# A change to a kernel

A Trainium2 kernel in Tile. Each change is traced through the code before it is run; then its result is given, and at the end why.

## The inputs

The reference program's inputs, by name, type and shape:

~~~text
x: float32 [4, 1024, 256]
ctx_1024: float32 [4, 77, 256]
mask_BxS2_bk0: bool [4, 77]
L0_attn_Wq: float32 [128, 256]
L0_attn_bq: float32 [128]
L0_attn_Wk: float32 [128, 256]
L0_attn_bk: float32 [128]
L0_attn_Wv: float32 [128, 256]
L0_attn_bv: float32 [128]
L0_attn_Wo: float32 [256, 128]
L0_attn_bo: float32 [256]
L0_xattn_w_q: float32 [256, 256]
L0_xattn_b_q: float32 [256]
L0_xattn_w_kv: float32 [256, 512]
L0_xattn_b_kv: float32 [512]
L0_xattn_w_out: float32 [256, 256]
L0_xattn_b_out: float32 [256]
L0_ffn_ln_g: float32 [256]
L0_ffn_ln_b: float32 [256]
L0_ffn_w1: float32 [1024, 256]
L0_ffn_w2: float32 [256, 1024]
L1_attn_Wq: float32 [256, 256]
L1_attn_bq: float32 [256]
L1_attn_Wk: float32 [256, 256]
L1_attn_bk: float32 [256]
L1_attn_Wv: float32 [256, 256]
L1_attn_bv: float32 [256]
L1_attn_Wo: float32 [256, 256]
L1_attn_bo: float32 [256]
L1_attn_conv_w: float32 [16, 16, 3]
L1_attn_conv_b: float32 [16]
L1_xattn_ln_x_g: float32 [256]
L1_xattn_ln_x_b: float32 [256]
L1_xattn_ln_l_g: float32 [256]
L1_xattn_ln_l_b: float32 [256]
L1_xattn_q_gamma: float32 [64]
L1_xattn_k_gamma: float32 [64]
L1_xattn_W_q: float32 [256, 256]
L1_xattn_W_kv: float32 [256, 512]
L1_xattn_W_out: float32 [256, 256]
L1_xattn_b_out: float32 [256]
L1_ffn_gate_w: float32 [8, 256]
L1_ffn_w_gate: float32 [8, 256, 352]
L1_ffn_w_up: float32 [8, 256, 352]
L1_ffn_w_down: float32 [8, 352, 256]
L1_ffn_sw_gate: float32 [256, 704]
L1_ffn_sw_up: float32 [256, 704]
L1_ffn_sw_down: float32 [704, 256]
~~~

## The kernel

This version passes the check below. Parts that the changes do not touch are left out, as marked.

~~~python
# ... lines 1 to 4 stand in the diff
from concourse import bass_isa, mybir
from concourse.masks import make_identity
F32 = mybir.dt.float32
BF16 = mybir.dt.bfloat16
I32 = mybir.dt.int32
U8 = mybir.dt.uint8
AF = mybir.ActivationFunctionType
ALU = mybir.AluOpType
AX = mybir.AxisListType
PSUM = bass.MemoryType.PSUM
P = 128
B, S, D = 4, 1024, 256
Z = 77
NTB = S // P
NT = B * NTB
# ... lines 20 to 22 left out
class Net:
# ... lines 24 to 39 left out
    def load(self, pool, name, shape, pattern=None, **sizes):
        t = pool.tile(shape, self.ins[name].dtype, name=f"w_{name}")
        src = self.ins[name]
        self.nc.sync.dma_start(t, src.rearrange(pattern, **sizes) if pattern else src)
        return t
# ... lines 45 to 54 left out
    def stats(self, pool, src, tag):
        nc = self.nc
        n = src.shape[1]
# ... lines 58 to 63 left out
    def normalize(self, dst, src, mv, r):
        for t in range(src.shape[1]):
# ... lines 66 to 68 left out
    def transposed(self, dst, src, ps):
        nc = self.nc
        for t in range(0, src.shape[1], 2):
            pt = ps.tile([P, 2, 2, P], F32, name="pt")
            for c in range(2):
                for k in range(2):
                    nc.tensor.transpose(
                        pt[:, c, k, :], src[:, t + k, c * P : (c + 1) * P], self.ident
                    )
            out = dst[:, :, t * P : (t + 2) * P]
            self.copy(out, pt.rearrange("p c k q -> p c (k q)"))
# ... lines 80 to 86 left out
    def normalized_t(self, b, pool, ps):
        mv, r = self.stats(pool, self.X[b], "x")
        xn = pool.tile([P, NTB, D], F32, name="xn")
        self.normalize(xn, self.X[b], mv, r)
        xnT = pool.tile([P, 2, S], F32, name="xnT")
        self.transposed(xnT, xn, ps)
        return xnT
    def add_row(self, b, row):
        self.nc.gpsimd.tensor_tensor(
            self.X[b], self.X[b], row.unsqueeze(1).to_broadcast([P, NTB, D]), ALU.add
        )
def l0_attn(net):
    tc, nc = net.tc, net.nc
    with ExitStack() as ctx:
        w = ctx.enter_context(tc.tile_pool(name="w1", bufs=1))
        p2 = ctx.enter_context(tc.tile_pool(name="p1_2", bufs=2))
        p3 = ctx.enter_context(tc.tile_pool(name="p1_3", bufs=3))
        ps_s = ctx.enter_context(tc.tile_pool(name="ps1_s", bufs=2, space=PSUM))
        ps_t = ctx.enter_context(tc.tile_pool(name="ps1_t", bufs=2, space=PSUM))
        ps_o = ctx.enter_context(tc.tile_pool(name="ps1_o", bufs=2, space=PSUM))
        wq, wk, wv = (
            net.load(w, f"L0_attn_W{n}T", [P, 2, P], "(c p) h -> p c h", p=P) for n in "qkv"
        )
        wo = net.load(w, "L0_attn_WoT", [P, D])
        bq = net.load(w, "L0_attn_bq", [P, 1])
        bk = net.load(w, "L0_attn_bk", [P, 1])
        bv = net.load_row(w, "L0_attn_bv", P)
        bo = net.load_row(w, "L0_attn_bo", D)
        causal = net.load(w, "c_causal", [P, P])
        scale = float(np.float32(P) ** np.float32(-0.5))
        for b in range(B):
            xnT = net.normalized_t(b, p2, ps_t)
            net.add_row(b, bo)
            qT = p2.tile([P, S], F32, name="qT")
            kT = p2.tile([P, S], F32, name="kT")
            for wt, bias, dst in ((wq, bq, qT), (wk, bk, kT)):
                for n in range(2):
                    cols = bass.ts(n, 512)
                    po = ps_o.tile([P, 512], F32, name="po")
                    for c in range(2):
                        nc.tensor.matmul(
                            po, wt[:, c, :], xnT[:, c, cols], start=(c == 0), stop=(c == 1)
                        )
                    nc.scalar.activation(dst[:, cols], po, AF.Identity, bias=bias)
            v = p2.tile([P, NTB, P], F32, name="v")
            for g in range(2):
                po = ps_o.tile([P, 4, P], F32, name="po")
                for t in range(4):
                    for c in range(2):
                        nc.tensor.matmul(
                            po[:, t, :], xnT[:, c, bass.ts(4 * g + t, P)], wv[:, c, :],
                            start=(c == 0), stop=(c == 1),
                        )
                nc.vector.tensor_tensor(
                    v[:, 4 * g : 4 * g + 4, :], po, bv.unsqueeze(1).to_broadcast([P, 4, P]), ALU.add
                )
            aT = p2.tile([P, S], F32, name="aT")
            rinv = p2.tile([P, NTB], F32, name="rinv")
            for i in range(NTB):
                n = (i + 1) * P
                sc = ps_s.tile([P, S], F32, name="sc")
# ... lines 148 to 157 left out
                pr = p3.tile([P, S], F32, name="pr")
# ... lines 159 to 162 left out
                for j in range(0, i + 1, 4):
                    m = min(4, i + 1 - j)
                    pt = ps_t.tile([P, 4, P], F32, name="pt")
# ... lines 166 to 168 left out
                po = ps_o.tile([P, 512], F32, name="po")
                for j in range(i + 1):
                    nc.tensor.matmul(
                        po[:, :P], v[:, j, :], prT[:, j, :], start=(j == 0), stop=(j == i)
                    )
                net.copy(aT[:, bass.ts(i, P)], po[:, :P])
                py = ps_o.tile([P, 512], F32, name="po")
# ... lines 176 to 180 left out
def l0_xattn(net):
    tc, nc = net.tc, net.nc
    H, dh, R = 16, 16, 4
    with ExitStack() as ctx:
        w = ctx.enter_context(tc.tile_pool(name="w2", bufs=1))
        p1 = ctx.enter_context(tc.tile_pool(name="p2_1", bufs=1))
        p2 = ctx.enter_context(tc.tile_pool(name="p2_2", bufs=2))
        ps_s = ctx.enter_context(tc.tile_pool(name="ps2_s", bufs=2, space=PSUM))
        ps_t = ctx.enter_context(tc.tile_pool(name="ps2_t", bufs=4, space=PSUM))
        wq = net.load(w, "L0_xattn_w_q", [P, 2, D], "(c p) f -> p c f", p=P)
        wkv = net.load(w, "L0_xattn_w_kv", [P, 2, 2 * D], "(c p) f -> p c f", p=P)
        bq = net.load(w, "L0_xattn_b_q", [P, 2])
        bk = net.load(w, "L0_xattn_b_k", [P, 2])
        bv = net.load_row(w, "L0_xattn_b_v", D)
        bo = net.load_row(w, "L0_xattn_b_out", D)
        ctxT = net.load(w, "ctxT", [P, 2, B, Z], "(c p) b z -> p c b z", p=P)
        pair = net.load(w, "c_pair", [P, 2])
        triu = net.load(w, "c_triu", [P, Z])
        sel = net.load(w, "c_sel", [P, 4, Z])
        wo = w.tile([P, 2, D], F32, name="wo")
        rows = net.ins["L0_xattn_w_out"].rearrange("(c r t d) f -> t r d c f", c=2, r=R, t=2)
        for t in range(2):
            for r in range(R):
                at = (t * R + r) * dh
                nc.sync.dma_start(wo[at : at + dh], rows[t, r])
# ... lines 206 to 208 left out
        for c in range(2):
            pt = ps_t.tile([P, 512], F32, name="pt")
# ... lines 211 to 222 left out
        for b in range(B):
            pt = ps_t.tile([P, 512], F32, name="pt")
# ... lines 225 to 236 left out
        def prologue(b):
            qT = p2.tile([P, 2, S], F32, name="qT", bufs=3)
            qTs[b] = qT
            xn = p1.tile([P, NTB, D], F32, name="xn")
            xnT = p1.tile([P, 2, S], F32, name="xnT")
            mv, r = net.stats(p2, net.X[b], "x")
            yield
            def normal(k):
                t = slice(2 * k, 2 * k + 2)
                net.normalize(xn[:, t, :], net.X[b][:, t, :], mv[:, t, :], r[:, t])
            def turn(k):
                t = slice(2 * k, 2 * k + 2)
                net.transposed(xnT[:, :, 2 * k * P : (2 * k + 2) * P], xn[:, t, :], ps_t)
            def query(n, c):
                pt = ps_t.tile([P, 512], F32, name="pt")
                for d in range(2):
                    nc.tensor.matmul(
                        pt, wq[:, d, bass.ts(c, P)], xnT[:, d, bass.ts(n, 512)],
                        start=(d == 0), stop=(d == 1),
                    )
                nc.scalar.activation(
                    qT[:, c, bass.ts(n, 512)], pt, AF.Identity, bias=bq[:, c : c + 1]
                )
            normal(0)
            normal(1)
            yield
            turn(0)
            normal(2)
            yield
            turn(1)
            normal(3)
            net.add_row(b, bo)
            yield
            turn(2)
            query(0, 0)
            yield
            turn(3)
            query(0, 1)
            yield
            query(1, 0)
            yield
            query(1, 1)
        def maxima(u, t, neg):
            b, n = divmod(u, 2)
# ... lines 281 to 283 left out
            for a in range(2):
                sc = ps_s.tile([P, 2, 512], F32, name="sc")
                scs.append(sc)
            for c in range(2):
                for r in range(R):
                    at = slice(32 * r, 32 * r + 32)
                    nc.tensor.matmul(
                        scs[r // 2][:, r % 2, 2 * c * Z : (2 * c + 2) * Z], qT[at, c, q : q + P],
                        kb[at, b, c].rearrange("p t z -> p (t z)"), start=True, stop=True,
                    )
            for a, sc in enumerate(scs):
                s4 = sc[:, :, : 4 * Z].rearrange("p r (j z) -> p r j z", z=Z)
                if q < Z:
                    for r in range(2):
                        nc.vector.tensor_tensor(
                            s4[:, r], s4[:, r], triu.unsqueeze(1).to_broadcast([P, 4, Z]),
# ... lines 300 to 304 left out
            def turned():
                pt = ps_t.tile([P, 512], F32, name="pt")
# ... lines 307 to 309 left out
        def exponentials(u, j, neg):
            b, n = divmod(u, 2)
            c, t = divmod(j, 2)
            cols = bass.ts(n, 512)
            pr = p2.tile([P, R, 512], F32, name="pr")
            scs = [ps_s.tile([P, 2, 512], F32, name="sc") for _ in range(2)]
            for k in range(2):
                for r in range(R):
                    at = slice(32 * r, 32 * r + 32)
                    lhs = kb[at, b, c, t, :] if k == 0 else sel[at, j, :]
                    rhs = qTs[b][at, c, cols] if k == 0 else neg[at, :]
# ... lines 321 to 331 left out
        def weigh(u, j, pr, oT):
            b = u // 2
            c, t = divmod(j, 2)
            po = ps_t.tile([P, 512], F32, name="pt")
            for r in range(R):
                nc.tensor.matmul(
                    po[32 * r : 32 * r + 32, :], v[:Z, b, 8 * c + 2 * r + t, :], pr[:Z, r, :],
                    start=True, stop=True,
                )
            nc.scalar.copy(oT[:, j, :], po)
        def outcome(u, t, oT):
            b, n = divmod(u, 2)
            pt = ps_t.tile([P, 512], F32, name="pt")
# ... lines 345 to 350 left out
            nc.vector.tensor_tensor(
                o.rearrange("p (h d) -> p h d", h=H), p16[:, :, :dh],
                rinv.unsqueeze(2).to_broadcast([P, H, dh]), ALU.mult,
            )
            yield
            pt = ps_t.tile([P, 512], F32, name="pt")
# ... lines 357 to 360 left out
            yield
            py = ps_t.tile([P, 512], F32, name="pt")
# ... lines 363 to 368 left out
        def piece():
            while ahead:
                try:
                    return next(ahead[0])
                except StopIteration:
                    ahead.pop(0)
        with tc.manual_schedule(engines={mybir.EngineType.PE}):
            ahead.append(prologue(0))
# ... lines 377 to 380 left out
            for u in range(-1, U + 2):
                if u % 2 and (u + 1) // 2 + 1 < B:
                    ahead.append(prologue((u + 1) // 2 + 1))
# ... lines 384 to 388 left out
                for s in range(4):
                    turned = maxima(u + 1, s, following) if u + 1 < U else None
                    if weighing:
                        weigh(*weighing.pop())
                    part = outcome(*done.pop(0)) if done else iter(())
                    next(part, None)
                    if 0 <= u < U:
                        weighing.append((u, s, exponentials(u, s, neg), oT))
                    if turned:
                        turned()
                    next(part, None)
                    piece()
                    next(part, None)
# ... lines 402 to 406 left out
class Quantile:
    def __init__(self, net, n, pool, ps, tag):
        nc = net.nc
        self.net, self.n, self.pool, self.ps, self.tag = net, n, pool, ps, tag
        at = np.float32(1.0 - 0.005) * np.float32(n - 1)
        self.lo, hi = int(np.floor(at)), int(np.ceil(at))
        self.w_hi = np.float32(at - np.floor(at))
        self.w_lo = np.float32(1.0) - self.w_hi
# ... lines 415 to 419 left out
    def search(self, chunks, eighth=None):
# ... lines 421 to 428 left out
        for bit in range(30, -1, -1):
# ... lines 430 to 440 left out
            count = pool.tile([P, 1], F32, name=f"count_{tag}", bufs=2)
            nc.vector.tensor_reduce(count, pc, AX.X, ALU.add)
            keep = pool.tile([P, 1], I32, name=f"keep_{tag}", bufs=2)
# ... lines 444 to 510 left out
    nc.vector.tensor_reduce(part, flat, AX.X, ALU.add, apply_absolute_value=True)
# ... lines 512 to 520 left out
def l0_ffn(net):
# ... lines 522 to 524 left out
    with ExitStack() as ctx:
        keep = ctx.enter_context(tc.tile_pool(name="k3", bufs=1))
        ps = ctx.enter_context(tc.tile_pool(name="ps3", bufs=1, space=PSUM))
        hqT = keep.tile([P, 2, B * S], BF16, name="hqT")
        c1 = keep.tile([P, 1], F32, name="c1")
        with ExitStack() as inner:
            pool = inner.enter_context(tc.tile_pool(name="p3a", bufs=1))
            ps_t = inner.enter_context(tc.tile_pool(name="ps3_t", bufs=2, space=PSUM))
# ... lines 533 to 619 left out
        ps_o = ctx.enter_context(tc.tile_pool(name="ps3_o", bufs=2, space=PSUM))
        for n in range(NG):
# ... lines 622 to 626 left out
            for k in range(4):
                po = ps_o.tile([P, D], F32, name="po")
# ... lines 629 to 646 left out
def l1_attn(net):
# ... lines 648 to 651 left out
    with ExitStack() as ctx:
        w = ctx.enter_context(tc.tile_pool(name="w4", bufs=1))
        p1 = ctx.enter_context(tc.tile_pool(name="p4_1", bufs=1))
        p2 = ctx.enter_context(tc.tile_pool(name="p4_2", bufs=2))
        ps_s = ctx.enter_context(tc.tile_pool(name="ps4_s", bufs=3, space=PSUM))
        ps_t = ctx.enter_context(tc.tile_pool(name="ps4_t", bufs=1, space=PSUM))
        ps_o = ctx.enter_context(tc.tile_pool(name="ps4_o", bufs=1, space=PSUM))
# ... lines 659 to 684 left out
        def keys(b):
            xn = p1.tile([P, NTB, D], F32, name="xn")
            net.normalize(xn, net.X[b], mv[:, b], r[:, b * NTB : (b + 1) * NTB])
            xnT = p1.tile([P, 2, S], F32, name="xnT")
# ... lines 689 to 721 left out
        def queries_of(xnT):
            qT = p1.tile([P, 2, S], F32, name="qT")
            for c in range(2):
                sc = ps_s.tile([P, 2, 512], F32, name="sc")
                for n in range(2):
                    for d in range(2):
                        nc.tensor.matmul(
                            sc[:, n, :], wq[:, d, bass.ts(c, P)], xnT[:, d, bass.ts(n, 512)],
                            start=(d == 0), stop=(d == 1),
                        )
                nc.vector.tensor_scalar(
                    qT[:, c, :], sc.rearrange("p n q -> p (n q)"), bq[:, c : c + 1],
                    1.0 / np.sqrt(dh), ALU.add, ALU.mult,
                )
            return qT
        def values(xnT):
            for t in range(0, NTB, 4):
                sc = ps_s.tile([P, 4, D], F32, name="sc")
                for k in range(4):
                    for d in range(2):
                        nc.tensor.matmul(
                            sc[:, k, :], xnT[:, d, bass.ts(t + k, P)], wv[:, d, :],
# ... lines 744 to 750 left out
        def unit(qT, km, h, queries, n, tops):
# ... lines 752 to 764 left out
            nc.vector.tensor_tensor(
                pr, sc, top.unsqueeze(1).to_broadcast([P, KT, Q2]), ALU.subtract
# ... lines 767 to 771 left out
        def weigh(po, prs, g, n):
            for j in range(KT):
                for e in range(4):
                    nc.tensor.matmul(
                        po[32 * e : 32 * e + 32, n, :], v[:, n * KT + j, 4 * g + e, :],
                        prs[e][:, j, :], start=(j == 0), stop=(j == KT - 1),
                    )
        def together(po, tops, out):
# ... lines 780 to 785 left out
            nc.vector.tensor_tensor(fs, po, fs, ALU.mult)
# ... lines 787 to 792 left out
            nc.vector.tensor_tensor(
                df.rearrange("p (j r) -> p j r", r=32), o4,
                rs.unsqueeze(2).to_broadcast([P, Q2 // 32, 32]), ALU.mult,
            )
            nc.vector.transpose(out, df)
        def project_out(b, oT):
            for i in range(NTB):
                py = ps_t.tile([P, 2, 2, P], F32, name="pt").rearrange("p a b q -> p (a b q)")
# ... lines 801 to 807 left out
        with tc.manual_schedule(engines={mybir.EngineType.PE}):
            xnT, kT = keys(0)
            kms = mixed(kT, 0)
            for b in range(B):
                qT = queries_of(xnT)
                tasks.run()
                values(xnT)
                oT = p1.tile([P, G, S], F32, name="oT")
                for g in range(G):
                    for i in range(0, NTB, 2):
                        if g == G - 1 and i == NTB - 2 and b < B - 1:
                            xnT, kT = keys(b + 1)
                        queries = bass.ts(i // 2, Q2)
                        po = ps_o.tile([P, 2, Q2], F32, name="po")
                        tops = p2.tile([P, 2, Q2], F32, name="tops")
                        for n in range(2):
                            prs = []
                            for h in range(4 * g, 4 * g + 4):
                                tasks.tick()
                                prs.append(unit(qT, kms[h, n], h, queries, n, tops))
                            tasks.add(2, lambda po=po, prs=prs, g=g, n=n: weigh(po, prs, g, n))
                        tasks.add(2, lambda po=po, tops=tops, out=oT[:, g, queries]: together(po, tops, out))
# ... lines 830 to 835 left out
def l1_xattn(net, then=None):
    tc, nc = net.tc, net.nc
    H, dh = 4, 64
    NK = S + Z
    with ExitStack() as ctx:
        w = ctx.enter_context(tc.tile_pool(name="w5", bufs=1))
        p1 = ctx.enter_context(tc.tile_pool(name="p5_1", bufs=1))
        p2 = ctx.enter_context(tc.tile_pool(name="p5_2", bufs=2))
        ps_s = ctx.enter_context(tc.tile_pool(name="ps5_s", bufs=1, space=PSUM))
        ps_t = ctx.enter_context(tc.tile_pool(name="ps5_t", bufs=2, space=PSUM))
        ps_o = ctx.enter_context(tc.tile_pool(name="ps5_o", bufs=1, space=PSUM))
        wq = net.load(w, "L1_xattn_W_q", [P, 2, D], "(c p) f -> p c f", p=P)
        wkv = net.load(w, "L1_xattn_W_kv", [P, 2, 2 * D], "(c p) f -> p c f", p=P)
        wo = net.load(w, "L1_xattn_W_out", [P, 2, D], "(c p) f -> p c f", p=P)
        bo = net.load_row(w, "L1_xattn_b_out", D)
        xg = net.load_row(w, "L1_xattn_ln_x_g", D)
# ... lines 852 to 854 left out
        gq = net.load(w, "L1_xattn_q_gamma", [P, 1])
        gk = net.load(w, "L1_xattn_k_gamma", [P, 1])
        nc.vector.tensor_scalar(gq, gq, float(dh) ** -0.5, None, ALU.mult)
        c = net.load(w, "ctx", [Z, B, D], "b z d -> z b d")
        m8 = net.load(w, "mask", [1, B * Z // 4]).bitcast(U8)
# ... lines 860 to 878 left out
        nc.vector.tensor_tensor(c, c, xg[:Z].unsqueeze(1).to_broadcast([Z, B, D]), ALU.mult)
        nc.vector.tensor_tensor(c, c, xb[:Z].unsqueeze(1).to_broadcast([Z, B, D]), ALU.add)
        cT = w.tile([P, 2, B, P], F32, name="cT")
        for d in range(2):
            pt = ps_t.tile([P, 4, P], F32, name="pt")
# ... lines 884 to 886 left out
        def rms(t, n, rows, tag):
            sq = p1.tile([P, NTB, D], F32, name="yT")[:, :n, :]
            nc.gpsimd.tensor_tensor(sq[:rows], t, t, ALU.mult)
            r = p1.tile([P, n, H], F32, name=f"ss_{tag}")
# ... lines 891 to 897 left out
            nc.vector.tensor_tensor(t4, t4, flat.unsqueeze(2).to_broadcast([rows, n * H, dh]), ALU.mult)
        def prologue(b, got):
            mv, r = net.stats(p2, net.X[b], "x")
            y = p1.tile([P, NTB, D], F32, name="y")
# ... lines 902 to 905 left out
            nc.gpsimd.tensor_tensor(y, y, lg.unsqueeze(1).to_broadcast([P, NTB, D]), ALU.mult)
            nc.gpsimd.tensor_tensor(y, y, lb.unsqueeze(1).to_broadcast([P, NTB, D]), ALU.add)
            for _ in range(4):
                yield
            yT = p1.tile([P, 2, S], F32, name="yT")
            for t in range(0, NTB, 2):
                if t % 4 == 0:
                    yield
                pt = ps_t.tile([P, 2, 2, P], F32, name="pt")
# ... lines 915 to 918 left out
            q = p1.tile([P, NTB, D], F32, name="y")
            k = p1.tile([P, NTB, D], F32, name="k")
            v = p2.tile([P, NTB, D], F32, name="v")
            kc = p1.tile([Z, 1, D], F32, name="kc")
            vc = p2.tile([Z, D], F32, name="vc")
            for t in range(NTB):
                if t % 2 == 0:
                    yield
                pk = ps_t.tile([P, 512], F32, name="pt")
                for d in range(2):
                    yt = yT[:, d, bass.ts(t, P)]
                    nc.tensor.matmul(pk, yt, wkv[:, d, :], start=(d == 0), stop=(d == 1))
                nc.scalar.copy(k[:, t, :], pk[:, :D])
                nc.vector.tensor_copy(v[:, t, :], pk[:, D:])
                pq = ps_t.tile([P, 512], F32, name="pt")
# ... lines 934 to 937 left out
            pk = ps_t.tile([P, 512], F32, name="pt")
            for d in range(2):
                nc.tensor.matmul(pk[:Z], cT[:, d, b, :Z], wkv[:, d, :], start=(d == 0), stop=(d == 1))
            nc.scalar.copy(kc[:, 0, :], pk[:Z, :D])
            nc.vector.tensor_copy(vc, pk[:Z, D:])
# ... lines 943 to 945 left out
            qT = p2.tile([P, 2, S], F32, name="qT")
            kT = p2.tile([P, 2, S], F32, name="kT")
            kcT = p2.tile([P, 2, 2, Z], F32, name="kcT")
            nc.gpsimd.memset(kcT, 0.0)
            for _ in range(3):
                yield
            for src, dst, g in ((q, qT, gq), (k, kT, gk)):
                if src is k:
                    yield
                for t in range(0, NTB, 4):
                    for d in range(2):
                        pt = ps_t.tile([P, 4, P], F32, name="pt")
# ... lines 958 to 963 left out
            yield
            for d in range(2):
                pt = ps_t.tile([P, 4, P], F32, name="pt")
# ... lines 967 to 970 left out
            got.append((qT, kT, kcT, v, vc))
        def scores(b, batch, d, i):
            qT, kT, kcT = batch[:3]
            lhsT = qT[:, d, bass.ts(i, P)]
            sc = [ps_s.tile([P, S], F32, name=f"sc{e}") for e in range(2)]
# ... lines 976 to 997 left out
        def exponentials(sc, sx, nb, rs):
            sm = p2.tile([P, 2, 2], F32, name="sm")
            pr = [p2.tile([P, NK], F32, name="pr", bufs=3) for e in range(2)]
            for e in range(2):
                nc.scalar.activation(
                    pr[e][:, :S], sc[e], AF.Exp, bias=nb[:, e : e + 1], accum_out=sm[:, 0, e : e + 1]
                )
            for e in range(2):
                nc.scalar.activation(
                    pr[e][:, S:], sx[:, e, :], AF.Exp, bias=nb[:, e : e + 1],
# ... lines 1008 to 1012 left out
        def turned(pr, prT, cols):
            for e in range(2):
                copy = nc.vector.tensor_copy if e else nc.scalar.copy
                for j in range(0, NTB, 4):
                    pt = ps_t.tile([P, 4, P], F32, name="pt")
# ... lines 1018 to 1020 left out
                if e == 0:
                    yield
            pt = ps_t.tile([P, 4, P], F32, name="pt")
            for e in range(2):
                nc.tensor.transpose(pt[:Z, e, :], pr[e][:, S:NK], net.ident)
            nc.vector.tensor_copy(prT[:Z, :, NTB, cols], pt[:Z, :2, :])
        def weighed(batch, prT, d, rinv, oT):
            v, vc = batch[3:]
            rb = p2.tile([P, 2, 2, dh], F32, name="rb", bufs=1)
            nc.gpsimd.tensor_copy(rb, rinv.unsqueeze(3).to_broadcast([P, 2, 2, dh]))
            po = ps_o.tile([P, 2 * P], F32, name="po")
            for j in range(NTB + 1):
                if j in (2, 4, 6):
                    yield
                if j == 4:
                    pt = ps_t.tile([P, 4, P], F32, name="pt")
# ... lines 1037 to 1042 left out
                for e in range(2):
                    cols = slice((2 * d + e) * dh, (2 * d + e + 1) * dh)
                    out = po[e * dh : (e + 1) * dh, :]
# ... lines 1046 to 1051 left out
            nc.vector.tensor_tensor(oT[:, d, :], po, rt.rearrange("p u q -> p (u q)"), ALU.mult)
        def project_out(b, i, oT):
            for u in range(2):
                yield
                py = ps_t.tile([P, 512], F32, name="pt")
# ... lines 1057 to 1063 left out
        def step(queue, pieces=1):
            for _ in range(pieces):
                while queue:
                    try:
                        next(queue[0])
                        break
                    except StopIteration:
                        queue.pop(0)
        with tc.manual_schedule(engines={mybir.EngineType.PE, mybir.EngineType.Activation}):
            got = []
            for _ in prologue(0, got):
                pass
# ... lines 1076 to 1081 left out
            for b in range(B):
                while ahead:
                    step(ahead)
                batch = got.pop()
                if b < B - 1:
                    ahead.append(prologue(b + 1, got))
                for i in range(0, NTB, 2):
                    oT = p2.tile([P, 2, 2 * P], F32, name="oT")
                    for d in range(2):
                        prT = p2.tile([P, 2, NTB + 1, 2 * P], F32, name="prT")
                        rinv = p2.tile([P, 2, 2], F32, name="rinv", bufs=3)
                        for u in range(2):
# ... lines 1094 to 1101 left out
                            turning.append(turned(pr, prT, bass.ts(u, P)))
                            if u == 1:
                                after.append(weighed(batch, prT, d, rinv, oT))
                                if d == 1:
                                    after.append(project_out(b, i, oT))
# ... lines 1107 to 1110 left out
class Moe:
    E, F, FS, K = 8, 352, 704, 2
    BLOCKS = 2 * NT + E - 1
# ... lines 1114 to 1116 left out
        self.net = net
    def load_shared(self, pool):
        net, nc = self.net, self.net.nc
        whole = self.FS // P * P
        half = self.FS - whole
        self.gate = net.load(pool, "L1_ffn_gate_wT", [P, 2, self.E], "(c p) e -> p c e", p=P)
        self.order = net.load(pool, "c_order", [P, self.E])
# ... lines 1124 to 1130 left out
        self.swd = pool.tile([P, whole // P + 1, D], F32, name="swd")
        src = net.ins["L1_ffn_sw_down"]
        nc.sync.dma_start(
            self.swd[:, : whole // P, :], src[:whole, :].rearrange("(c p) d -> p c d", p=P)
        )
        nc.sync.dma_start(self.swd[half:, whole // P, :], src[whole:, :])
    def load_experts(self, pool):
# ... lines 1138 to 1144 stand in the diff
            for k, name in enumerate(("gate", "up")):
                src = net.ins[f"L1_ffn_w_{name}"][e].rearrange("(c p) f -> p c f", p=P)
                nc.sync.dma_start(self.wgu[:, e, :, k, :], src)
            src = net.ins["L1_ffn_w_down"][e]
            whole = F // P
            nc.sync.dma_start(
                self.wd[:, e, :whole, :], src[: whole * P, :].rearrange("(c p) d -> p c d", p=P)
            )
            nc.sync.dma_start(self.wd[: F - whole * P, e, whole, :], src[whole * P :, :])
    def logits(self, b, xnT, pg):
        for t in range(NTB):
            for c in range(2):
                self.net.nc.tensor.matmul(
                    pg[:, b * NTB + t, :], xnT[:, c, b * S + t * P : b * S + (t + 1) * P],
                    self.gate[:, c, :], start=(c == 0), stop=(c == 1),
                )
    def choose(self, logits, pool, keep):
        nc, E = self.net.nc, self.E
        shape = [P, NT, E]
        def wide(t):
            return t.unsqueeze(2).to_broadcast(shape)
        m = pool.tile([P, NT], F32, name="m")
        p = pool.tile(shape, F32, name="p")
# ... lines 1168 to 1182 stand in the diff
            nc.vector.tensor_tensor(hot, hot, order, ALU.mult)
            nc.vector.tensor_reduce(m, hot, AX.X, ALU.max)
            nc.vector.tensor_tensor(hot, order, wide(m), ALU.is_equal)
# ... lines 1186 to 1198 stand in the diff
        while k < n:
            s = pool.tile([P, n, last], F32, name=f"{name}{k.bit_length() % 2}")
            nc.vector.tensor_tensor(s[:, k:, :], t[:, k:, :], t[:, : n - k, :], ALU.add)
            nc.vector.tensor_copy(s[:, :k, :], t[:, :k, :])
# ... lines 1203 to 1210 stand in the diff
        yield
        flat = "p n e -> p (n e)"
        pp = ps.tile([P, 512], F32, name="po")[:, : NT * E]
        nc.tensor.matmul(pp, self.net.ones, upto.rearrange(flat), start=True, stop=False)
        nc.tensor.matmul(pp, self.before, chosen.rearrange(flat), start=False, stop=True)
        pn = ps.tile([P, 512], F32, name="po")[:, :E]
        nc.tensor.matmul(pn, self.net.ones, upto[:, NT - 1, :], start=True, stop=True)
        whole = pool.tile([P, E], I32, name="whole")
        nc.vector.tensor_scalar(whole, pn, float(P - 1), None, ALU.add)
        nc.vector.tensor_scalar(whole, whole, 7, None, ALU.logical_shift_right)
        blocks = pool.tile([P, E, 1], F32, name="blocks")
        nc.vector.tensor_copy(blocks[:, :, 0], whole)
        ends = self.sums(pool, blocks, E, 1, "ends")[:, :, 0]
        begins = pool.tile([P, E], F32, name="begins")
        nc.vector.tensor_tensor(begins, ends, blocks[:, :, 0], ALU.subtract)
        place = pool.tile([P, NT, E], F32, name="place")
        nc.vector.scalar_tensor_tensor(
# ... lines 1228 to 1233 stand in the diff
            nc.vector.tensor_tensor(hots[k], hots[k], place, ALU.mult)
            nc.vector.tensor_reduce(slot[:, k, :], hots[k], AX.X, ALU.add)
        nc.vector.tensor_copy(self.slot, slot)
        part = pool.tile([P, 2, NT], I32, name="part")
        self.row = pool.tile([P, 2, NT], F32, name="row")
        self.block = pool.tile([P, 2, NT], F32, name="block")
        nc.vector.tensor_scalar(part, self.slot, P - 1, None, ALU.bitwise_and)
# ... lines 1241 to 1246 stand in the diff
            nc.vector.scalar_tensor_tensor(
                expert, self.count[:, : self.BLOCKS], ends[:, e : e + 1], expert,
                ALU.is_ge, ALU.add,
            )
# ... lines 1251 to 1276 stand in the diff
        with ExitStack() as ctx:
            w = ctx.enter_context(tc.tile_pool(name="w6b", bufs=1))
            self.load_experts(w)
            p1 = ctx.enter_context(tc.tile_pool(name="p6_1", bufs=1))
            p2 = ctx.enter_context(tc.tile_pool(name="p6_2", bufs=2))
            phase = ctx.enter_context(ExitStack())
            early1 = phase.enter_context(tc.tile_pool(name="p6_e1", bufs=1))
            early = phase.enter_context(tc.tile_pool(name="p6_e", bufs=2))
            late = None
            dram = ctx.enter_context(
                tc.tile_pool(name="dram6", bufs=1, space=bass.MemoryType.DRAM)
            )
            ps_t = ctx.enter_context(tc.tile_pool(name="ps6_t", bufs=2, space=PSUM))
            ps_h = ctx.enter_context(tc.tile_pool(name="ps6_h", bufs=2, space=PSUM))
            ps_o = ctx.enter_context(tc.tile_pool(name="ps6_o", bufs=2, space=PSUM))
            rows = out.rearrange("(b t p) d -> b p t d", b=B, p=P)
            xrows = dram.tile([B * S, D], F32, name="xrows")
            yrows = dram.tile([self.BLOCKS * P, D], F32, name="yrows")
            xnT = p1.tile([P, 2, B * S], F32, name="xnT")
# ... lines 1296 to 1306 stand in the diff
                cols = bass.ts(n, 512)
                g = p2.tile([P, whole + 1, 512], F32, name="g")
                half = P // 2
                def second(k):
                    po = ps_o.tile([P, 512], F32, name="po")
                    for j in range(whole + 1):
                        at = slice(half, P) if j == whole else slice(0, P)
                        nc.tensor.matmul(
                            po[:, :D], g[at, j, bass.ts(k, P)], self.swd[at, j, :],
# ... lines 1316 to 1318 left out
                    nc.vector.tensor_tensor(x, po[:, :D], x, ALU.add)
                for j in range(whole + 1):
                    ph = ps_h.tile([P, 2, 512], F32, name="ph")
                    if j < whole:
                        fs = bass.ts(j, P)
                        for k, wt in enumerate((self.swg, self.swu)):
                            for c in range(2):
                                nc.tensor.matmul(
                                    ph[:, k, :], wt[:, c, fs], xnT[:, c, cols],
# ... lines 1328 to 1331 left out
                    else:
                        for c in range(2):
                            nc.tensor.matmul(
                                ph[:, 0, :], self.sw2[:, c].rearrange("p k f -> p (k f)"),
                                xnT[:, c, cols], start=(c == 0), stop=(c == 1),
                            )
                        top = slice(half, P)
                        nc.scalar.activation(g[top, j, :], ph[:half, 0, :], AF.Silu)
                        nc.vector.tensor_tensor(g[top, j, :], ph[top, 0, :], g[top, j, :], ALU.mult)
                    if before and 1 <= j <= 4:
                        before(j - 1)
# ... lines 1343 to 1358 stand in the diff
                )
                state[j] = dict(x=x)
            def turned(j):
                s = state[j]
                pt = ps_t.tile([P, 512], F32, name="pt")
                for c in range(2):
                    nc.tensor.transpose(pt[:, bass.ts(c, P)], s["x"][:, bass.ts(c, P)], net.ident)
                s["xT"] = late.tile([P, 2, P], F32, name="xgT", bufs=3)
                nc.scalar.copy(s["xT"].rearrange("p c q -> p (c q)"), pt[:, : 2 * P])
            def hidden(j):
                s = state[j]
                s["e"] = nc.values_load(
                    self.expert[0:1, j : j + 1], engines=(mybir.EngineType.PE,),
                    min_val=0, max_val=E - 1,
# ... lines 1373 to 1381 left out
                s["g"] = late.tile([P, F], F32, name="gg", bufs=3)
                nc.scalar.activation(s["g"], ph[:, 0, :F], AF.Silu)
                nc.vector.tensor_tensor(s["g"], ph[:, 1, :F], s["g"], ALU.mult)
            def hidden_turned(j):
                s = state[j]
                pt = ps_t.tile([P, 512], F32, name="pt")
# ... lines 1388 to 1392 left out
                s["gT"] = late.tile([P, FC, P], F32, name="gT", bufs=3)
# ... lines 1394 to 1399 left out
            def outcome(j):
                s = state.pop(j)
                po = ps_o.tile([P, 512], F32, name="po")
                for c in range(FC):
                    m = min(P, F - c * P)
                    nc.tensor.matmul(
                        po[:, :D], s["gT"][:m, c, :],
                        wd[:m, bass.ds(s["e"] * (FC * D) + c * D, D)],
                        start=(c == 0), stop=(c == FC - 1),
                    )
                y = late.tile([P, D], F32, name="y", bufs=4)
                nc.vector.tensor_copy(y, po[:, :D])
                nc.sync.dma_start(yrows[j * P : (j + 1) * P, :], y)
            def combined(n):
# ... lines 1414 to 1420 stand in the diff
                                ap=self.slot[:, k, t : t + 1], axis=0
# ... lines 1422 to 1443 stand in the diff
                for j in range(6):
                    gathered(j)
                for j in range(self.BLOCKS + 3):
                    if j + 6 < self.BLOCKS + 0:
                        gathered(j + 6)
                    if j < self.BLOCKS:
                        turned(j)
                    if 0 <= j - 1 < self.BLOCKS:
                        hidden(j - 1)
                    if 0 <= j - 2 < self.BLOCKS:
# ... lines 1454 to 1467 stand in the diff
                        nc.sync.dma_start(rows[b][:, at, :], net.X[b][:, at, :])
def network(tc, ins, out, phases=range(6)):
    with ExitStack() as ctx:
        const = ctx.enter_context(tc.tile_pool(name="const", bufs=1))
        net = Net(tc, ins, const)
        net.load_x()
# ... lines 1474 to 1491 left out
def arrays_of(inputs):
    a = {k: np.asarray(v) for k, v in inputs.items()}
    d = {"x": a["x"].reshape(B * S, D), "ctx": a["ctx_1024"]}
    d["ctxT"] = a["ctx_1024"].transpose(2, 0, 1)
    d["mask"] = np.ascontiguousarray(a["mask_BxS2_bk0"]).reshape(1, B * Z).view(np.int32)
# ... lines 1497 to 1519 left out
    cw = np.repeat(a["L1_attn_conv_w"].transpose(1, 0, 2), 16, axis=0)
    d["L1_attn_conv_w"] = cw.reshape(2, P, 16, 3).transpose(1, 0, 2, 3)
    for n in "qk":
        d[f"L1_xattn_{n}_gamma"] = np.tile(a[f"L1_xattn_{n}_gamma"], 2).reshape(P, 1)
    d["L1_ffn_gate_wT"] = a["L1_ffn_gate_w"].T
    row, col = np.arange(P)[:, None], np.arange(P)[None, :]
    d["c_causal"] = np.where(col > row, np.float32(NEG), np.float32(0))
    d["c_pair"] = (row // 16 % 2 == np.arange(2)[None, :]).astype(np.float32)
    sel = (row % 32 == np.arange(4)[None, :]).astype(np.float32)
    d["c_sel"] = np.broadcast_to(sel[:, :, None], (P, 4, Z))
    d["c_triu"] = np.where(np.arange(Z)[None, :] >= row, np.float32(1e12), np.float32(0))
# ... lines 1531 to 1537 stand in the diff
    from concourse.bass_utils import run_bass_kernel_spmd
    arrays = arrays_of(inputs)
    nc = bacc.Bacc("TRN2", target_bir_lowering=False, num_devices=1)
    ins = {
        k: nc.dram_tensor(f"in_{k}", v.shape, mybir.dt.from_np(v.dtype), kind="ExternalInput").ap()
        for k, v in arrays.items()
    }
    out = nc.dram_tensor("out_0", (B * S, D), F32, kind="ExternalOutput").ap()
# ... lines 1546 to 1548 left out
    return r.results[0]["out_0"].reshape(B, S, D)
~~~

## The check

Each version is built for the chip and then run in the instruction-level simulator with its race detector on. The run must end, and the outputs must be finite and agree with the reference within bounds. A version can fail by a data race, a semaphore race, a deadlock, NaN or inf, wrong values, a read of memory that it has not written, or a refusal by the build. The simulator fills memory that was never written with NaN and refuses most reads of bytes that still belong to an earlier tile. Tile gives a tile its slot at its first write; tiles of one tag take their slots in the order in which the code first writes them, while other ready work may be reordered; a deadlock over slots is found when the kernel is built. The race detector takes semaphore waits and drains, with what follows from them, as order. Queue order serves between TensorE's matmuls and transposes, except in the row-tile case below; on another engine it does not order a compute instruction's write after an earlier compute instruction's read, whatever the distance. It also counts as data races, when nothing orders them, two engines on one PSUM bank and 32-partition quadrant, reads included; two matmuls from different row tiles of one tiling mode into one bank and quadrant; and two Pool instructions in which different Q7 cores both read or both write the same 16 partitions, the cores being counted from each operand's start partition. A wait on an engine's compute instruction covers its earlier compute instructions. Most reads of SBUF or PSUM bytes last written under another tensor's name are refused, padding included.

## Change 1, to the kernel above

~~~diff
--- before.py
+++ after.py
@@ -1,4 +1,5 @@
 from contextlib import ExitStack
+from itertools import chain
 import numpy as np
 import concourse.bass as bass
 import concourse.tile as tile
@@ -1138,7 +1139,7 @@
         net, nc, E, F = self.net, self.net.nc, self.E, self.F
         self.before = net.load(pool, "c_before", [P, P])
         self.count = net.load(pool, "c_count", [P, P])
-        self.token = net.load(pool, "c_token", [P, NT])
+        self.token = net.load(pool, "c_token", [P, 1])
         self.wgu = pool.tile([P, E, 2, 2, F], F32, name="wgu")
         self.wd = pool.tile([P, E, self.FC, D], F32, name="wd")
         for e in range(E):
@@ -1168,15 +1169,17 @@
         nc.vector.tensor_reduce(m, logits, AX.X, ALU.max)
         nc.vector.tensor_tensor(p, logits, wide(m), ALU.subtract)
         nc.scalar.activation(p, p, AF.Exp)
+        yield
         nc.vector.tensor_reduce(m, p, AX.X, ALU.add)
         nc.vector.reciprocal(m, m)
         nc.vector.tensor_tensor(p, p, wide(m), ALU.mult)
-        hots = []
-        weights = keep.tile([P, 2, NT], F32, name="weights")
+        hots = self.hots = []
+        weights = self.weights = keep.tile([P, 2, NT], F32, name="weights")
         left = pool.tile(shape, F32, name="left")
         nc.vector.tensor_copy(left, p)
         order = self.order.unsqueeze(1).to_broadcast(shape)
         for k in range(2):
+            yield
             hot = pool.tile(shape, F32, name=f"hot{k}")
             nc.vector.tensor_reduce(weights[:, k, :], left, AX.X, ALU.max)
             nc.vector.tensor_tensor(hot, left, wide(weights[:, k, :]), ALU.is_equal)
@@ -1186,13 +1189,13 @@
             hots.append(hot)
             if k == 0:
                 nc.vector.scalar_tensor_tensor(left, hot, -2.0, left, ALU.mult, ALU.add)
+        yield
         nc.vector.tensor_tensor(m, weights[:, 0, :], weights[:, 1, :], ALU.add)
         nc.vector.tensor_scalar(m, m, 1e-20, None, ALU.add)
         nc.vector.reciprocal(m, m)
         nc.vector.tensor_scalar(m, m, 2.5, None, ALU.mult)
         for k in range(2):
             nc.vector.tensor_tensor(weights[:, k, :], weights[:, k, :], m, ALU.mult)
-        return hots, weights
     def sums(self, pool, t, n, last, name):
         nc = self.net.nc
         k = 1
@@ -1203,8 +1206,8 @@
             t = s
             k *= 2
         return t
-    def places(self, hots, pool, keep, ps):
-        nc, E = self.net.nc, self.E
+    def places(self, pool, keep, ps):
+        nc, E, hots = self.net.nc, self.E, self.hots
         chosen = pool.tile([P, NT, E], F32, name="chosen")
         nc.vector.tensor_tensor(chosen, hots[0], hots[1], ALU.add)
         upto = self.sums(pool, chosen, NT, E, "upto")
@@ -1228,6 +1231,7 @@
             place, begins.unsqueeze(1).to_broadcast([P, NT, E]), float(P),
             pp.rearrange("p (n e) -> p n e", e=E), ALU.mult, ALU.add,
         )
+        yield
         self.slot = keep.tile([P, 2, NT], I32, name="slot")
         slot = pool.tile([P, 2, NT], F32, name="fslot")
         for k in range(2):
@@ -1241,6 +1245,7 @@
         nc.vector.tensor_copy(self.row, part)
         nc.vector.tensor_scalar(part, self.slot, 7, None, ALU.logical_shift_right)
         nc.vector.tensor_copy(self.block, part)
+        yield
         expert = pool.tile([P, self.BLOCKS], F32, name="expert")
         nc.vector.memset(expert, 0.0)
         for e in range(E - 1):
@@ -1251,26 +1256,48 @@
         self.expert = keep.tile([P, self.BLOCKS], I32, name="iexpert")
         nc.vector.tensor_copy(self.expert, expert)
     def tokens_of(self, p2, keep, ps):
-        nc, n = self.net.nc, self.BLOCKS
-        pk = ps.tile([P, 512], F32, name="po")[:, :n]
-        for k in range(2):
-            for t in range(NT):
-                if (k * NT + t) % 4 == 0:
-                    yield
-                row = p2.tile([P, P], F32, name="hrow", bufs=4)
-                nc.vector.tensor_scalar(
-                    row, self.count, self.row[:, k, t : t + 1], None, ALU.is_equal
-                )
-                tok = p2.tile([P, n], F32, name="htok", bufs=4)
-                nc.vector.tensor_scalar(
-                    tok, self.count[:, :n], self.block[:, k, t : t + 1],
-                    self.token[:, t : t + 1], ALU.is_equal, ALU.mult,
-                )
+        nc, n, C = self.net.nc, self.BLOCKS, 8
+        pk = ps.tile([P, 512], F32, name="po")[:, : 2 * n]
+        made = []
+        def products(at, row, tok):
+            for t in range(C):
                 nc.tensor.matmul(
-                    pk, row, tok, start=(k + t == 0), stop=(k == 1 and t == NT - 1)
-                )
+                    pk, row[:, t, :], tok[:, t].rearrange("p k n -> p (k n)"),
+                    start=(at + t == 0), stop=(at + t == 2 * NT - 1),
+                )
+        for at in range(0, 2 * NT, C):
+            k, t = divmod(at, NT)
+            hot = p2.tile([P, C, P + 2 * n], BF16, name="xn")
+            row = hot[:, :, :P]
+            nc.vector.tensor_tensor(
+                row, self.count.unsqueeze(1).to_broadcast([P, C, P]),
+                self.row[:, k, t : t + C].unsqueeze(2).to_broadcast([P, C, P]), ALU.is_equal,
+            )
+            yield
+            tok = hot[:, :, P:].rearrange("p t (k n) -> p t k n", k=2)
+            shape = [P, C, n]
+            nc.vector.tensor_tensor(
+                tok[:, :, 1, :], self.count[:, :n].unsqueeze(1).to_broadcast(shape),
+                self.block[:, k, t : t + C].unsqueeze(2).to_broadcast(shape), ALU.is_equal,
+            )
+            nc.vector.tensor_tensor(
+                tok[:, :, 0, :], tok[:, :, 1, :],
+                self.count[:, t : t + C].unsqueeze(2).to_broadcast(shape), ALU.mult,
+            )
+            nc.vector.tensor_scalar(
+                tok[:, :, 1, :], tok[:, :, 1, :], self.token[:, 0:1], None, ALU.mult
+            )
+            if made:
+                products(*made.pop())
+            made.append((at, row, tok))
+            yield
+        products(*made.pop())
+        tokens = p2.tile([P, n], F32, name="ftok", bufs=1)
+        nc.vector.tensor_copy(tokens, pk[:, n:])
         self.tokens = keep.tile([P, n], I32, name="tokens")
-        nc.vector.tensor_copy(self.tokens, pk)
+        nc.vector.scalar_tensor_tensor(
+            self.tokens, pk[:, :n], float(P), tokens, ALU.mult, ALU.add
+        )
     def run(self, out):
         net, nc, tc = self.net, self.net.nc, self.net.tc
         E, F, FC, GU = self.E, self.F, self.FC, self.GU
@@ -1296,11 +1323,16 @@
             def prologue(b):
                 mv, r = net.stats(early, net.X[b], "x")
                 xn = early.tile([P, NTB, D], F32, name="xn")
+                yield
                 net.normalize(xn, net.X[b], mv, r)
                 nc.sync.dma_start(
                     xrows[b * S : (b + 1) * S, :].rearrange("(t p) d -> p t d", p=P), xn
                 )
-                net.transposed(xnT[:, :, b * S : (b + 1) * S], xn, ps_t)
+                for t in range(0, NTB, 2):
+                    yield
+                    at = b * S + t * P
+                    net.transposed(xnT[:, :, at : at + 2 * P], xn[:, t : t + 2, :], ps_t)
+                yield
                 self.logits(b, xnT, logits)
             def shared(n, before):
                 whole = self.FS // P
@@ -1343,16 +1375,16 @@
                     yield
                 got.append(second)
             got = []
-            def all_of(n, between=None):
+            def all_of(n, between=None, pieces=1):
                 before = got.pop() if got else None
                 for _ in shared(n, before):
-                    if between:
+                    for _ in range(pieces if between else 0):
                         next(between, None)
             wgu = self.wgu.rearrange("p e c k f -> p (e c k f)")
             wd = self.wd.rearrange("p e c d -> p (e c d)")
             state = {}
             def gathered(j):
-                x = late.tile([P, D], F32, name="xg", bufs=8)
+                x = late.tile([P, D], F32, name="row", bufs=14)
                 nc.gpsimd.indirect_dma_start(
                     out=x, out_offset=None, in_=xrows,
                     in_offset=bass.IndirectOffsetOnAxis(ap=self.tokens[:, j : j + 1], axis=0),
@@ -1414,7 +1446,7 @@
                 for t in range(4 * n, 4 * n + 4):
                     x = net.X[t // NTB][:, t % NTB, :]
                     for k in range(2):
-                        y = late.tile([P, D], F32, name="yg", bufs=6)
+                        y = late.tile([P, D], F32, name="row", bufs=14)
                         nc.gpsimd.indirect_dma_start(
                             out=y, out_offset=None, in_=yrows,
                             in_offset=bass.IndirectOffsetOnAxis(
@@ -1422,22 +1454,23 @@
                             ),
                         )
                         nc.vector.scalar_tensor_tensor(
-                            x, y, weights[:, k, t : t + 1], x, ALU.mult, ALU.add
+                            x, y, self.weights[:, k, t : t + 1], x, ALU.mult, ALU.add
                         )
-            with tc.manual_schedule(engines={mybir.EngineType.PE}):
+            with tc.manual_schedule(engines={mybir.EngineType.PE, mybir.EngineType.DVE}):
                 pg = ps_o.tile([P, 512], F32, name="po")
                 logits = pg[:, : NT * E].rearrange("p (n e) -> p n e", e=E)
-                for b in range(B):
-                    prologue(b)
-                hots, weights = self.choose(logits, early1, p1)
-                places = self.places(hots, early1, p1, ps_o)
-                next(places)
-                all_of(0)
-                next(places, None)
-                tokens = self.tokens_of(early, p1, ps_o)
+                for _ in prologue(0):
+                    pass
+                others = chain(
+                    *(prologue(b) for b in range(1, B)), self.choose(logits, early1, p1)
+                )
+                all_of(0, others, 4)
+                routing = chain(
+                    others, self.places(early1, p1, ps_o), self.tokens_of(early, p1, ps_o)
+                )
                 for n in range(1, 4):
-                    all_of(n, tokens)
-                for _ in tokens:
+                    all_of(n, routing, 2)
+                for _ in routing:
                     pass
                 phase.close()
                 late = ctx.enter_context(tc.tile_pool(name="p6_l", bufs=1))
@@ -1454,14 +1487,14 @@
                         hidden_turned(j - 2)
                     if 0 <= j - 3 < self.BLOCKS:
                         outcome(j - 3)
-                for n in range(4):
-                    combined(n)
-                for n in range(4, 8):
+                for n, tiles in ((4, ()), (5, (0, 1)), (6, (2, 3)), (7, (4, 5, 6))):
                     all_of(n)
-                    combined(n)
+                    for k in tiles:
+                        combined(k)
                 last = got.pop()
                 for k in range(4):
                     last(k)
+                combined(7)
                 for b in range(B):
                     for n in range(2):
                         at = slice(4 * n, 4 * n + 4)
@@ -1531,7 +1564,7 @@
     d["c_order"] = np.broadcast_to(np.arange(8, 0, -1, dtype=np.float32), (P, 8))
     d["c_before"] = np.where(row < col, np.float32(0), np.float32(-1))
     d["c_count"] = np.broadcast_to(np.arange(P, dtype=np.float32), (P, P))
-    d["c_token"] = (row + P * np.arange(NT)[None, :]).astype(np.float32)
+    d["c_token"] = row.astype(np.float32)
     return {k: np.ascontiguousarray(v) for k, v in d.items()}
 def kernel(**inputs):
     import concourse.bacc as bacc
~~~

### Trace

1. Hunks in diff order.
 - Import: `chain` is added.
 - `load_experts`: `c_token` shrinks from [P, NT] to [P, 1].
 - `choose`: becomes a generator with four yields; `hots` and `weights` move onto `self`.
 - `places`: reads `self.hots` and gains two yields.
 - `tokens_of`: is rewritten with BF16 tiles `hot` under tag "xn", PSUM `pk` of 2n columns, and a tile "ftok".
 - `prologue`: becomes a generator, with the transposition cut in four.
 - `all_of`: takes `pieces`.
 - `gathered` and `combined`: "xg" (8) and "yg" (6) merge into "row" (14).
 - Schedule: DVE order becomes manual, the prologues overlap `all_of(0)`, and the `combined` calls move.
 - `c_token`: becomes `row`, of shape (128, 1).

2. Does every piece run before its result is needed? `whole = 704 // 128 = 5`, so `shared` loops j = 0..5 and yields six times.
 - `all_of(0, others, 4)` makes 24 `next` calls. A prologue yields 1 + 4 + 1 = 6 times, so three give 18; `choose` yields 1 + 2 + 1 = 4. That is 22 yields, and call 23 ends the chain. `choose` is complete before `all_of(1)`.
 - `routing` begins with the exhausted `others`, then `places` with 3 yields, then `tokens_of` with 8 trips of 2. That is 19 yields against 36 calls, and `for _ in routing` drains any rest.
 - `hots = self.hots` sits in a generator body, so it is read at the first `next` of `places`, after `choose`. `if between` tests a chain object, which is true.

3. Does `shared` read `xnT` before it is written? n = 0 reads columns 0..511, from batch 0, whose prologue is drained first by `for _ in prologue(0)`. n = 1 reads 512..1023, also batch 0; n = 2 and 3 read batch 1, ready after step 2. In `prologue(b)`, t = 0, 2, 4, 6 give `at = b*1024 + t*128`, each with 256 columns; `transposed` sees a source of two tiles and does one trip. All 1024 columns are covered before `self.logits`.
 `second` changes `net.X`, but its first call is in `all_of(1)`, since `got` is empty at n = 0. By then the prologues have read every `X[b]`.

4. Can the two "po" slots block? `pg` takes one at the logits of batch 0 and is live until `choose` subtracts from `logits`. Only `second` uses "po" in `shared`, and `before` is None for n = 0, so `pg` meets no rival. Its groups each use `start` on the same bank, but c = 0 and c = 1 are adjacent, so no open group loses its bits.
 In `all_of(1)` at j = 0, the first piece computes `upto` and the second makes `pp` and `pn`, both read by DVE before the next yield. `second(0)` follows at j = 1. `pk` then holds one slot from the first `products` to the end, while each `second(k)` fills and empties the other. The slot is given at first write, so the early `ps.tile` call for `pk` takes nothing.

5. Manual DVE order: does it make a cycle with manual PE order? Both follow code order, so a cycle needs a tile whose slot is freed only by a later instruction in the code.
 - "xn" in `early`, two slots: trip i writes hot i, then issues `products` of i-1. Hot i needs hot i-2, whose products were issued in trip i-1. The first two trips take slots of `xn` tiles that were transposed and stored earlier in the code.
 - "g", two slots: `second` of n-1 reads its tile during `shared(n)`; tile n-2 is finished by then.
 - "row", 14 slots: up to six or seven gathers run ahead and `turned` consumes them; all 71 precede the first `combined`, which uses each `y` at once.
 No tile waits for a later instruction. The body of `net.copy` is left out, so how its engine choice sits with a manual DVE cannot be read here.

6. `tokens_of` by numbers: BLOCKS = 71, so `pk` is 142 fp32 columns, 568 bytes, inside a bank. `hot` is 8 × 270 × 2 = 4320 bytes, under the 8192 of `xn`, so the shared tag does not grow.
 - Trip at = 0: k = 0, t = 0. `row` is 1 where the column equals `self.row`; `tok[.., 1, :]` marks the block; `tok[.., 0, :]` is that mark times `count[t]`; then plane 1 is multiplied by `token`, which is p.
 - Trip at = 32: k = 1, t = 0. Trip at = 56: t = 24, with `count[:, 24:32]` giving 24..31.
 - `start` is true only at at + t = 0, `stop` at 63.
 Plane 0 sums t and plane 1 sums p for the one token in a slot, so t * 128 + p matches the old `row + P * t`. An empty slot gives 0 as before.

7. Does BF16 lose bits? The values are 0, 1, t ≤ 31 and p ≤ 127, all within 8 significant bits. One nonzero product per slot is accumulated in fp32, and the final combine is in fp32 with integers below 4096. The result is exact.

8. Legality of operands. The DVE inputs mix BF16 and fp32 streams; the Trainium skill describes the engine's compute as fp32 internally, with stream elements converted on load. Plane 1 starts at 199 × 2 = 398 bytes in a row, a multiple of the element size, which is the alignment the Trainium skill's SBUF page requires. The final `scalar_tensor_tensor` has one PSUM tensor, `pk[:, :n]`, and SBUF `tokens`, so the single-PSUM-input rule in the Trainium skill's PSUM page holds. Both matmul operands are BF16 over 128 partitions, with contiguous 128 and 142 columns.

9. Are all bytes of `hot` written under its name first? `row` fills 0..127, and planes 1 and 0 fill 199..269 and 128..198, for all eight t. The matmul reads only these. `tensor_scalar` overwrites plane 1 after `tensor_tensor` read it on the same engine; queue order would not serve, but Tile tracks that write-after-read on one tile and issues the wait. `self.token[:, 0:1]` comes from the load, shape (128, 1) on both sides.

10. Lifetimes at `phase.close()`: `self.row`, `self.block` and the `hots` live in `early1`, and their last readers are in the drained `routing`. `self.weights`, `self.slot`, `self.tokens` and `self.expert` are in p1 and survive.

11. The tail: `combined` runs for 0,1 then 2,3 then 4,5,6 then 7, each once, all after the last `outcome`. `second` for n = 7 runs through `last` before `combined(7)`. The additions into `X` commute up to rounding, and the stores follow in the code.

12. Space: `hrow` (2048 bytes) and `htok` (1136) leave, `ftok` (284) enters, and "row" equals 8 + 6 slots. Nothing grows.

13. No fault was found. The riskiest new access is `hot` sharing "xn" while `pk` holds a "po" slot; it is closed by `products(*made.pop())`, which frees the older tile one trip before reuse. The remaining doubt is the unseen `net.copy` under manual DVE order. The forecast is a pass.

Verdict before the run: it passes the check (chance of passing: 80 in 100).

### Result

The version passed the check. It also gave the right result on a Trainium2 chip.

## Why change 1 passed

A near version deadlocked:

~~~text
DeadlockException: Deadlock detected!
Tile po_39494 (needed by I-39495, InstMatmult from kernel.py::1347) is waiting for a slot of tag 'po' (without tag= or offset=, a tile's tag is its name) of pool 'ps6_o' (bufs=2); all of that tag's slots are held by po_39482, po_39485.
If the tiles on a line above must be live at the same time, raise bufs= for their tag or give some of them another tag.
  line 1580, in kernel: with tile.TileContext(nc) as tc:
~~~

From that version to this one:

~~~diff
--- before.py
+++ after.py
@@ -1219,5 +1219,4 @@
         pn = ps.tile([P, 512], F32, name="po")[:, :E]
         nc.tensor.matmul(pn, self.net.ones, upto[:, NT - 1, :], start=True, stop=True)
-        yield
         whole = pool.tile([P, E], I32, name="whole")
         nc.vector.tensor_scalar(whole, pn, float(P - 1), None, ALU.add)
~~~

The change could most easily have broken at the two "po" slots of `ps_o`. `places` takes both, for `pp` and `pn`, while `second` needs one of its own.

Piece two of `all_of(1, routing, 2)` at j = 0 issues the matmuls into `pp` and `pn`. At j = 1, `before(j - 1)` runs `second(0)`, whose matmul needs a "po" slot. What keeps this right is the absence of a `yield` before both tiles are read: `whole` reads `pn`, the `scalar_tensor_tensor` into `place` reads `pp`, and only then comes the next `yield`.

The near version has a `yield` directly after the `pn` matmul. `second(0)` then comes first in code order. Its matmul waits for a slot. The DVE reads that would free one stand behind `second`'s own `tensor_tensor` in the manual DVE order, and that needs the matmul. The message reports this: an `InstMatmult` waits for tag 'po', whose slots are held by `po_39482` and `po_39485`, likely `pp` and `pn`.

The rule comes from the message and the check text: when all of a tag's slots are held, at least one must be freed by instructions that do not wait on the tile asking. The near version gave no program; this one was also right on the chip.

The trace in hindsight. Step 4 decided it: `pp` and `pn` are "both read by DVE before the next yield", and `second(0)` follows at j = 1. The near version removes exactly that. Recounted: 22 yields against 24 calls, 19 against 36, 142 columns and 4320 bytes all agree. Step 13 ranks `hot` under "xn" as the riskiest access, though the near run points at the slots of step 4. Step 5 left `net.copy` open because its body is left out; the pass settles that no slot deadlock arises from it in this version.

To carry over. When generator pieces are interleaved with other work under a manual order for both PE and DVE, count at each `yield` the slots of a shared tag still unread, and check that the code run there leaves itself a slot.
